# A change to a kernel

A Trainium2 kernel in Tile for eight cores. Each change is traced through the code before it is run; then its result is given, and at the end why.

## The reference

~~~python
import numpy as np
import jax
import jax.numpy as jnp
def _softmax(x, axis=-1):
    return jax.nn.softmax(x, axis=axis)
def _gelu(x):
    return jax.nn.gelu(x, approximate=True)
def _silu(x):
    return jax.nn.silu(x)
def _sigmoid(x):
    return jax.nn.sigmoid(x)
def _layernorm(x, axis=-1, eps=1e-05):
    m = jnp.mean(x, axis=axis, keepdims=True)
    v = jnp.var(x, axis=axis, keepdims=True)
    return (x - m) / jnp.sqrt(v + eps)
def _scatter_add(tgt, idx, src, axis=0):
    return tgt.at[idx].add(src)
def _segment_sum(src, seg, n):
    return jax.ops.segment_sum(src, seg, n)
kernel_name = 'mk_seq_postln_d1_jaxref_r8_19f16a'
def setup_float32(seed: int=0):
    np.random.seed(seed)
    _w = jnp.asarray
    def _L0_attn_setup():
        import jax, jax.numpy as jnp
        import numpy as np
        EMBED_DIM = 128
        key = jax.random.key(0)
        ks = jax.random.split(key, 9)
        B, S, D = (4, 512, EMBED_DIM)
        s = 1.0 / np.sqrt(D)
        inp = {'x': jax.random.normal(ks[0], (B, S, D), dtype=jnp.float32)}
        names = ['q', 'k', 'v', 'out']
        for i, n in enumerate(names):
            inp[f'w_{n}'] = jax.random.uniform(ks[1 + 2 * i], (D, D), jnp.float32, -s, s)
            inp[f'b_{n}'] = jax.random.uniform(ks[2 + 2 * i], (D,), jnp.float32, -s, s)
        return inp
    _L0_attn_in = _L0_attn_setup()
    def _L0_ffn_setup():
        import jax, jax.numpy as jnp
        import numpy as np
        IN_DIM = 128
        HIDDEN = 128
        OUT_DIM = 128
        NUM_EXPERTS = 16
        TOP_K = 2
        ROUTER_TEMP = 1.0
        LN_EPS = 1e-05
        def _layernorm(h, g, b):
            mu = jnp.mean(h, axis=-1, keepdims=True)
            var = jnp.mean(jnp.square(h - mu), axis=-1, keepdims=True)
            return (h - mu) * jax.lax.rsqrt(var + LN_EPS) * g + b
        key = jax.random.key(0)
        ks = jax.random.split(key, 8)
        s_in = 1.0 / np.sqrt(IN_DIM)
        s_h = 1.0 / np.sqrt(HIDDEN)
        x = jax.random.normal(ks[0], (4, 256, IN_DIM), dtype=jnp.float32)
        Wr = jax.random.uniform(ks[1], (IN_DIM, NUM_EXPERTS), jnp.float32, -s_in, s_in)
        br = jax.random.uniform(ks[2], (NUM_EXPERTS,), jnp.float32, -s_in, s_in)
        W1 = jax.random.uniform(ks[3], (NUM_EXPERTS, IN_DIM, HIDDEN), jnp.float32, -s_in, s_in)
        b1 = jax.random.uniform(ks[4], (NUM_EXPERTS, HIDDEN), jnp.float32, -s_in, s_in)
        g1 = jnp.ones((NUM_EXPERTS, HIDDEN), jnp.float32)
        be1 = jnp.zeros((NUM_EXPERTS, HIDDEN), jnp.float32)
        W2 = jax.random.uniform(ks[5], (NUM_EXPERTS, HIDDEN, OUT_DIM), jnp.float32, -s_h, s_h)
        b2 = jax.random.uniform(ks[6], (NUM_EXPERTS, OUT_DIM), jnp.float32, -s_h, s_h)
        return {'x': x, 'Wr': Wr, 'br': br, 'W1': W1, 'b1': b1, 'g1': g1, 'be1': be1, 'W2': W2, 'b2': b2}
    _L0_ffn_in = _L0_ffn_setup()
    _d = {'L0_attn_x': _L0_attn_in['x'], 'L0_attn_w_q': _L0_attn_in['w_q'], 'L0_attn_b_q': _L0_attn_in['b_q'], 'L0_attn_w_k': _L0_attn_in['w_k'], 'L0_attn_b_k': _L0_attn_in['b_k'], 'L0_attn_w_v': _L0_attn_in['w_v'], 'L0_attn_b_v': _L0_attn_in['b_v'], 'L0_attn_w_out': _L0_attn_in['w_out'], 'L0_attn_b_out': _L0_attn_in['b_out'], 'L0_ffn_Wr': _L0_ffn_in['Wr'], 'L0_ffn_br': _L0_ffn_in['br'], 'L0_ffn_W1': _L0_ffn_in['W1'], 'L0_ffn_b1': _L0_ffn_in['b1'], 'L0_ffn_g1': _L0_ffn_in['g1'], 'L0_ffn_be1': _L0_ffn_in['be1'], 'L0_ffn_W2': _L0_ffn_in['W2'], 'L0_ffn_b2': _L0_ffn_in['b2']}
    _x0 = _d['L0_attn_x']
    _d['L0_attn_x'] = jax.random.normal(jax.random.fold_in(jax.random.key(0), 1), (8, 1024, 128), dtype=_x0.dtype)
    del _x0
    return _d
def reference_float32(L0_attn_x, L0_attn_w_q, L0_attn_b_q, L0_attn_w_k, L0_attn_b_k, L0_attn_w_v, L0_attn_b_v, L0_attn_w_out, L0_attn_b_out, L0_ffn_Wr, L0_ffn_br, L0_ffn_W1, L0_ffn_b1, L0_ffn_g1, L0_ffn_be1, L0_ffn_W2, L0_ffn_b2):
    def _L0_attn_ref(x, w_q, b_q, w_k, b_k, w_v, b_v, w_out, b_out):
        import jax, jax.numpy as jnp
        import numpy as np
        EMBED_DIM = 128
        D = x.shape[-1]
        scaling = 1.0 / jnp.sqrt(jnp.asarray(D, x.dtype))
        q = jnp.einsum('bsd,ed->bse', x, w_q) + b_q
        k = jnp.einsum('bsd,ed->bse', x, w_k) + b_k
        v = jnp.einsum('bsd,ed->bse', x, w_v) + b_v
        scores = jnp.einsum('bqd,bkd->bqk', q, k) * scaling
        attn = jax.nn.softmax(scores, axis=-1)
        out = jnp.einsum('bqk,bkd->bqd', attn, v)
        return jnp.einsum('bsd,ed->bse', out, w_out) + b_out
    def _L0_ffn_ref(x, Wr, br, W1, b1, g1, be1, W2, b2):
        import jax, jax.numpy as jnp
        import numpy as np
        IN_DIM = 128
        HIDDEN = 128
        OUT_DIM = 128
        NUM_EXPERTS = 16
        TOP_K = 2
        ROUTER_TEMP = 1.0
        LN_EPS = 1e-05
        def _layernorm(h, g, b):
            mu = jnp.mean(h, axis=-1, keepdims=True)
            var = jnp.mean(jnp.square(h - mu), axis=-1, keepdims=True)
            return (h - mu) * jax.lax.rsqrt(var + LN_EPS) * g + b
        orig_shape = x.shape[:-1]
        x_flat = x.reshape(-1, x.shape[-1])
        logits = (x_flat @ Wr + br) / max(ROUTER_TEMP, 1e-06)
        probs = jax.nn.softmax(logits, axis=-1)
        topk_w, topk_idx = jax.lax.top_k(probs, TOP_K)
        topk_w = topk_w / jnp.clip(jnp.sum(topk_w, axis=-1, keepdims=True), 1e-09)
        h = jnp.einsum('nc,ech->neh', x_flat, W1) + b1
        h = _layernorm(h, g1, be1)
        h = jax.nn.gelu(h, approximate=False)
        expert_out = jnp.einsum('neh,eho->neo', h, W2) + b2
        sel = jnp.take_along_axis(expert_out, topk_idx[:, :, None], axis=1)
        y_flat = jnp.sum(sel * topk_w[:, :, None], axis=1)
        return y_flat.reshape(*orig_shape, y_flat.shape[-1])
    x = L0_attn_x
    x = _layernorm(x + _L0_attn_ref(x, L0_attn_w_q, L0_attn_b_q, L0_attn_w_k, L0_attn_b_k, L0_attn_w_v, L0_attn_b_v, L0_attn_w_out, L0_attn_b_out), axis=-1)
    x = _layernorm(x + _L0_ffn_ref(x, L0_ffn_Wr, L0_ffn_br, L0_ffn_W1, L0_ffn_b1, L0_ffn_g1, L0_ffn_be1, L0_ffn_W2, L0_ffn_b2), axis=-1)
    return x
_drawn_inputs = setup_float32
def setup_float32(seed=0):
    import zlib
    import numpy as np
    out = dict(_drawn_inputs(seed))
    spreads = {'L0_ffn_g1': (1.0, 0.2), 'L0_ffn_be1': (0.0, 0.292)}
    factors = {'L0_attn_b_q': 21.397, 'L0_attn_b_k': 64.0}
    for name, (base, spread) in spreads.items():
        noise = np.random.default_rng([zlib.crc32(name.encode()), seed]).standard_normal(out[name].shape)
        drawn = base * np.exp(spread * noise) if base else spread * noise
        out[name] = jnp.asarray(drawn.astype(out[name].dtype))
    for name, factor in factors.items():
        out[name] = (out[name] * factor).astype(out[name].dtype)
    return out
def setup_inputs():
    return {k: jnp.asarray(v).astype(jnp.bfloat16) for k, v in setup_float32(0).items()}
def reference(**inputs):
    out = reference_float32(**{k: v.astype(jnp.float32) for k, v in inputs.items()})
    return jax.tree.map(lambda v: v.astype(jnp.bfloat16), out)
~~~

## The kernel

This version passes the check below.

~~~python
import concourse.tile as tile
import concourse.bass as bass
from concourse import mybir
dt = mybir.dt
AF = mybir.ActivationFunctionType
ALU = mybir.AluOpType
AX = mybir.AxisListType
BF = dt.bfloat16
F32 = dt.float32
I32 = dt.int32
ISQ = 1.0 / (128.0 ** 0.5)
BETA = 0.25
def input_shard_spec():
    return {"L0_attn_x": (("core_a", "core_b", "hbm"), None, None)}
def kernel(tc, ins, outs):
    nc = tc.nc
    V, S, G, T = nc.vector, nc.scalar, nc.gpsimd, nc.tensor
    out = outs[0]
    PS = bass.MemoryType.PSUM
    with (
        tc.tile_pool(name="c", bufs=1) as c,
        tc.tile_pool(name="w", bufs=6) as wk,
        tc.tile_pool(name="ck", bufs=6) as ck,
        tc.tile_pool(name="s", bufs=6) as sm,
        tc.tile_pool(name="pq", bufs=5, space=PS) as pq,
        tc.tile_pool(name="ph", bufs=3, space=PS) as ph,
    ):
        ET = mybir.EngineType
        with tc.manual_schedule(engines={ET.PE, ET.Activation, ET.DVE, ET.Pool}):
            zero = c.tile([128, 512], BF, name="zero")
            V.memset(zero[:], 0.0)
            fb = ph.tile([128, 512], F32, name="h")
            for _ in range(8):
                T.matmul(fb[:], zero[:, 0:128], zero[:], start=True, stop=True)
            xb = c.tile([128, 8, 128], BF, name="xb")
            nc.sync.dma_start(out=xb[:], in_=ins["L0_attn_x"][0].rearrange("(p t) c -> p t c", t=8))
            wl = {}
            for n, e in (("k", S), ("q", S), ("v", nc.sync), ("out", S)):
                wl[n] = c.tile([128, 128], BF, name="w" + n)
                e.dma_start(out=wl[n][:], in_=ins["L0_attn_w_" + n][:, :])
            bq = c.tile([128, 1], BF, name="bq")
            nc.sync.dma_start(out=bq[:], in_=ins["L0_attn_b_q"][:].unsqueeze(1))
            wr = c.tile([128, 16], BF, name="wr")
            nc.sync.dma_start(out=wr[:], in_=ins["L0_ffn_Wr"][:, :])
            w1 = c.tile([128, 16, 128], BF, name="w1")
            nc.sync.dma_start(out=w1[:], in_=ins["L0_ffn_W1"][:].rearrange("e c h -> c e h"))
            bv = c.tile([128, 1], BF, name="bv")
            nc.sync.dma_start(out=bv[:], in_=ins["L0_attn_b_v"][:].unsqueeze(1))
            boc = c.tile([128, 1], BF, name="boc")
            nc.sync.dma_start(out=boc[:], in_=ins["L0_attn_b_out"][:].unsqueeze(1))
            w2 = c.tile([128, 16, 128], BF, name="w2")
            nc.sync.dma_start(out=w2[:], in_=ins["L0_ffn_W2"][:].rearrange("e h o -> h e o"))
            b1 = c.tile([16, 128], BF, name="b1")
            nc.sync.dma_start(out=b1[:], in_=ins["L0_ffn_b1"][:, :])
            be = c.tile([128, 128], BF, name="be")
            G.memset(be[:], 0.0)
            nc.sync.dma_start(out=be[0:16], in_=ins["L0_ffn_be1"][:, :])
            b2 = c.tile([128, 128], BF, name="b2")
            G.memset(b2[:], 0.0)
            nc.sync.dma_start(out=b2[0:16], in_=ins["L0_ffn_b2"][:, :])
            brb = c.tile([128, 16], BF, name="brb")
            nc.sync.dma_start(out=brb[:], in_=ins["L0_ffn_br"][:].partition_broadcast(128))
            gb = c.tile([128, 8, 128], BF, name="gb")
            gv = ins["L0_ffn_g1"][:].rearrange("(j two) h -> two j h", two=2)
            nc.sync.dma_start(out=gb[0:64], in_=gv[0].partition_broadcast(64))
            nc.sync.dma_start(out=gb[64:128], in_=gv[1].partition_broadcast(64))
            ir = c.tile([128, 128], dt.int16, name="ir")
            G.iota(ir[:], pattern=[[1, 128]], base=0, channel_multiplier=0)
            ipi = c.tile([128, 1], dt.int16, name="ipi")
            G.iota(ipi[:], pattern=[[0, 1]], base=0, channel_multiplier=1)
            ip = c.tile([128, 1], F32, name="ip")
            V.tensor_copy(ip[:], ipi[:])
            idn = c.tile([128, 128], BF, name="idn")
            V.tensor_scalar(idn[:], ir[:], ip[:], None, ALU.is_equal)
            Gc = c.tile([128, 144], BF, name="Gc")
            V.tensor_scalar(Gc[:, 0:128], idn[:], -1.0 / 128, None, ALU.add)
            cen = Gc[:, 0:128]
            tri = c.tile([128, 128], BF, name="tri")
            V.tensor_scalar(tri[:], ir[:], ip[:], None, ALU.is_ge)
            iA = c.tile([128, 40, 16], BF, name="iA")
            irb = ir[:, 0:40].unsqueeze(2).to_broadcast([128, 40, 16])
            V.tensor_scalar(iA[:], irb, 1.0, None, ALU.add)
            iB = c.tile([128, 40, 16], BF, name="iB")
            V.tensor_scalar(iB[:], irb, -1.0, 40.0, ALU.mult, ALU.add)
            b1s = c.tile([1, 128], BF, name="b1s")
            V.memset(b1s[:], 1.0 / (128 * BETA))
            nbeta = c.tile([128, 1], F32, name="nbeta")
            V.memset(nbeta[:], -BETA)
            Mall = c.tile([128, 8, 16], BF, name="Mall")
            one = c.tile([128, 128], BF, name="one")
            G.memset(one[:], 1.0)
            n40 = c.tile([128, 1], F32, name="n40")
            n24 = c.tile([128, 128], BF, name="n24")
            G.memset(n24[:], -24.0 / 128)
            xs2 = c.tile([128, 9], F32, name="xs2")
            uz = c.tile([128, 9], BF, name="uz")
            z4 = c.tile([128, 1], F32, name="z4")
            safe = c.tile([128, 1], F32, name="safe")
            fl = c.tile([128, 1], F32, name="fl")
            fi = c.tile([128, 1], I32, name="fi")
            evf = c.tile([128, 8, 1], F32, name="evf")
            WTs = []
            for h in range(2):
                WTs.append(c.tile([128, 4, 128], BF, name=f"WT{h}"))
                G.memset(WTs[h][:], 0.0)
            nh = c.tile([128, 16], F32, name="nh")
            G.memset(nh[:], -0.5)
            D = []
            for i in range(8):
                d = c.tile([128, 64, 16], BF, name=f"D{i}")
                dw = c.tile([128, 16, 64], BF, name=f"DW{i}")
                D.append((d, dw))
            def rsq_steps(v, n, E, y, scale=1.0 / 128):
                u = sm.tile([128, n], F32, name="rsu")
                return [
                    lambda: G.tensor_scalar(u[:], v, scale, 1e-5, ALU.mult, ALU.add),
                    lambda: G.tensor_tensor(y, u[:], nh[:, 0:n], ALU.pow),
                ]
            def weave(*lists):
                for k in range(max(len(x) for x in lists)):
                    for x in lists:
                        if k < len(x):
                            x[k]()
            def fill(ps, n):
                for _ in range(n):
                    T.matmul(ps, zero[:, 0:128], zero[:, 0:ps.shape[-1]], start=True, stop=True, skip_group_check=True)
            for i in range(8):
                dw = D[i][1]
                G.memset(dw[:, :, 40:64] if i % 2 == 0 else dw[:, :, 0:24], 0.0)
            ind = c.tile([128, 16, 64], BF, name="ind")
            V.tensor_copy(ind[:], idn[:, 0:16].unsqueeze(2).to_broadcast([128, 16, 64]))
            indf = ind[:].rearrange("p a b -> p (a b)")
            Va = c.tile([128, 8, 145], BF, name="Va")
            G.memset(Va[:, :, 144:145], 1.0)
            p0 = pq.tile([128, 512], F32, name="q")
            T.matmul(p0[:, 0:128], wl["q"][:], wl["k"][:], start=True, stop=True)
            T.matmul(p0[:, 128:129], wl["k"][:], bq[:], start=True, stop=True)
            T.matmul(p0[0:1, 256:384], bq[:], wl["k"][:], start=True, stop=True)
            Mb = c.tile([128, 128], BF, name="Mb")
            S.mul(Mb[:], p0[:, 0:128], ISQ)
            cr = c.tile([1, 128], BF, name="cr")
            S.mul(cr[:], p0[0:1, 256:384], ISQ / 8)
            cq = c.tile([128, 1], F32, name="cq")
            S.mul(cq[:], p0[:, 128:129], ISQ)
            jg = c.tile([128, 8, 128], BF, name="jg")
            V.tensor_tensor(jg[:], xb[:], xb[:], ALU.mult)
            V.tensor_reduce(xs2[:, 0:8], jg[:], AX.X, ALU.add)
            G.tensor_scalar(xs2[:, 0:8], xs2[:, 0:8], 64.0, 12800.0, ALU.add, ALU.min)
            G.tensor_scalar(xs2[:, 0:8], xs2[:, 0:8], 1.0 / 128, None, ALU.mult)
            for k in range(4):
                o = uz if k == 3 else xs2
                G.tensor_tensor(o[:, 0:8], xs2[:, 0:8], xs2[:, 0:8], ALU.mult)
            xTp = pq.tile([128, 8, 128], BF, name="q")
            for t in range(8):
                T.transpose(xTp[:, t], xb[:, t], idn[:])
            T.matmul(p0[:, 384:512], Mb[:], Mb[:], start=True, stop=False)
            T.matmul(p0[:, 384:512], cr[:], cr[:], start=False, stop=True)
            S.activation(p0[:, 0:128], p0[:, 384:512], AF.Square, accum_out=xs2[:, 8:9])
            S.activation(xs2[:, 8:9], xs2[:, 8:9], AF.Square)
            S.activation(uz[:, 8:9], xs2[:, 8:9], AF.Square)
            xT = c.tile([128, 8, 128], BF, name="xT")
            V.tensor_copy(xT[:, 0:4], xTp[:, 0:4])
            V.tensor_copy(xT[:, 4:8], xTp[:, 4:8])
            xTf = xT[:].rearrange("p a b -> p (a b)")
            qT = c.tile([128, 1024], BF, name="qT")
            for i in range(2):
                qp = pq.tile([128, 512], F32, name="q")
                T.matmul(qp[:], Mb[:], xTf[:, i * 512:(i + 1) * 512], start=True, stop=True)
                if i == 0:
                    S.activation(qT[:, 0:512], qp[:], AF.Identity, bias=cq[:])
                    kp = ph.tile([128, 512], F32, name="h")
                    for t in range(8):
                        T.matmul(kp[:, 0:1], one[:], uz[:, t:t + 1], start=(t == 0), stop=(t == 7))
                    T.matmul(kp[:, 1:2], one[:], uz[:, 8:9], start=True, stop=True)
                    V.tensor_scalar(z4[:], kp[:, 1:2], 1e-35, None, ALU.add)
                    V.tensor_scalar(safe[:], kp[:, 0:1], z4[:], (80.0 / 128) ** 16 / 128 ** 3, ALU.mult, ALU.is_le)
                else:
                    V.tensor_scalar(qT[:, 512:1024], qp[:], cq[:], safe[:], ALU.add, ALU.mult)
            PT = c.tile([128, 8, 1024], BF, name="PT")
            scn = [0]
            def scores(n):
                for _ in range(min(n, 16 - scn[0])):
                    k = scn[0]
                    scn[0] += 1
                    h, kb = k // 8, k % 8
                    sp = ph.tile([128, 512], F32, name="h")
                    T.matmul(sp[:], xT[:, kb], qT[:, h * 512:(h + 1) * 512], start=True, stop=True)
                    S.activation(PT[:, kb, h * 512:(h + 1) * 512], sp[:], AF.Exp, scale=1.0 if h else safe[:])
            w1c = c.tile([128, 16, 128], BF, name="w1c")
            wm1 = c.tile([128, 16], F32, name="wm1")
            f1 = c.tile([128, 16, 64], F32, name="wf1")
            f2 = c.tile([128, 16, 32], F32, name="wf2")
            f3 = c.tile([128, 16, 16], F32, name="wf3")
            def w1_sums():
                G.tensor_tensor(f1[:], w1[:, :, 0:64], w1[:, :, 64:128], ALU.add)
                G.tensor_tensor(f2[:], f1[:, :, 0:32], f1[:, :, 32:64], ALU.add)
                G.tensor_tensor(f3[:], f2[:, :, 0:16], f2[:, :, 16:32], ALU.add)
                V.tensor_reduce(wm1[:], f3[:], AX.X, ALU.add)
                bm = c.tile([16, 1], F32, name="bm1")
                bc = c.tile([16, 128], BF, name="b1c")
                V.tensor_reduce(bm[:], b1[:], AX.X, ALU.add)
                V.tensor_scalar(bm[:], bm[:], 1.0 / 128, None, ALU.mult)
                V.tensor_scalar(bc[:], b1[:], bm[:], None, ALU.subtract)
                nc.sync.dma_start(out=b1r[:], in_=bc[:])
                G.tensor_scalar(wm1[:], wm1[:], 1.0 / 128, None, ALU.mult)
            def w1_sub(*kk):
                if 0 in kk:
                    G.tensor_scalar(n40[:], safe[:], -1040.0, 1000.0, ALU.mult, ALU.add)
                for k in kk:
                    ks = slice(4 * k, 4 * k + 4)
                    G.tensor_tensor(w1h[:, ks], w1[:, ks], wm1[:, ks].unsqueeze(2).to_broadcast([128, 4, 128]), ALU.subtract)
            w1h = c.tile([128, 16, 128], BF, name="w1h")
            b1r = c.tile([1, 16, 128], BF, name="b1r")
            def centre_w1(k):
                ks = slice(4 * k, 4 * k + 4)
                wp = pq.tile([128, 4, 128], F32, name="q")
                T.matmul(wp[:], cen, w1h[:, ks], start=True, stop=False)
                T.matmul(wp[:], b1s[:], b1r[:, ks], start=False, stop=True)
                S.copy(w1c[:, ks], wp[:])
            scores(3)
            p1 = pq.tile([128, 512], F32, name="q")
            T.matmul(p1[:, 0:16], cen, wr[:], start=True, stop=True)
            V.tensor_copy(Gc[:, 128:144], p1[:, 0:16])
            wrl = c.tile([128, 16], BF, name="wrl")
            V.tensor_tensor(wrl[:], p1[:, 0:16], Gc[:, 128:144], ALU.subtract)
            scores(1)
            p2 = pq.tile([128, 512], F32, name="q")
            T.matmul(p2[:, 0:144], wl["out"][:], Gc[:], start=True, stop=True)
            wo2 = c.tile([128, 144], BF, name="wo2")
            V.tensor_copy(wo2[:], p2[:, 0:144])
            scores(1)
            p3 = pq.tile([128, 512], F32, name="q")
            T.matmul(p3[:, 0:144], wl["v"][:], wo2[:], start=True, stop=True)
            T.matmul(p3[:, 144:288], bv[:].to_broadcast([128, 128]), wo2[:], start=True, stop=False)
            T.matmul(p3[:, 144:288], boc[:].to_broadcast([128, 128]), Gc[:], start=False, stop=True)
            Ua = c.tile([128, 144], BF, name="Ua")
            V.tensor_copy(Ua[:], p3[:, 0:144])
            bo = c.tile([128, 144], F32, name="bo")
            V.tensor_copy(bo[:], p3[:, 144:288])
            scores(1)
            for h in range(3):
                n = (3, 3, 2)[h]
                vp = pq.tile([128, 512], F32, name="q")
                for i in range(n):
                    T.matmul(vp[:, i * 144:(i + 1) * 144], xT[:, 3 * h + i], Ua[:], start=True, stop=True)
                V.tensor_tensor(Va[:, 3 * h:3 * h + n, 0:144], vp[:, 0:n * 144].rearrange("p (a b) -> p a b", b=144),
                                bo[:].unsqueeze(1).to_broadcast([128, n, 144]), ALU.add)
                scores(1)
            xc = c.tile([128, 8, 144], F32, name="xc")
            for h in range(3):
                n = (3, 3, 2)[h]
                rp = pq.tile([128, 512], F32, name="q")
                for i in range(n):
                    T.matmul(rp[:, i * 144:(i + 1) * 144], xT[:, 3 * h + i], Gc[:], start=True, stop=True)
                    T.matmul(rp[:, i * 144 + 128:(i + 1) * 144], xT[:, 3 * h + i], wrl[:], start=False, stop=True,
                             skip_group_check=True)
                V.tensor_copy(xc[:, 3 * h:3 * h + n], rp[:, 0:n * 144].rearrange("p (a b) -> p a b", b=144))
            br = c.tile([128, 16], F32, name="br")
            V.scalar_tensor_tensor(br[:], ir[:, 0:16], -1e-6, brb[:], ALU.mult, ALU.add)
            x1 = c.tile([128, 8, 128], BF, name="x1")
            R = [dict() for _ in range(4)]
            A = [dict() for _ in range(2)]
            def av_tile(h, i, sc=False):
                if i == 0:
                    A[h]["za"] = wk.tile([128, 4, 144], F32, name="za", bufs=2)
                    A[h]["ri"] = sm.tile([128, 4], F32, name="ri")
                    A[h]["vs"] = sm.tile([128, 4], F32, name="vs")
                av = pq.tile([128, 512], F32, name="q")
                t = 4 * h + i
                o = 0
                for kb in range(8):
                    T.matmul(av[:, o:o + 145], PT[:, kb, t * 128:(t + 1) * 128], Va[:, kb], start=(kb == 0), stop=(kb == 7))
                    if kb == 3 and sc:
                        scores(1)
                if sc:
                    scores(1)
                A[h][i] = av
            def av_z(h, i):
                za, ri, vs, av = A[h]["za"], A[h]["ri"], A[h]["vs"], A[h][i]
                t = 4 * h + i
                o = 0
                jk = wk.tile([128, 128], BF, name="jv")
                return [
                    lambda: V.reciprocal(ri[:, i:i + 1], av[:, o + 144:o + 145]),
                    lambda: V.scalar_tensor_tensor(za[:, i], av[:, o:o + 144], ri[:, i:i + 1], xc[:, t], ALU.mult, ALU.add),
                    lambda: V.tensor_tensor_reduce(jk[:], za[:, i, 0:128], za[:, i, 0:128], 1.0, 0.0, ALU.mult, ALU.add,
                                                   vs[:, i:i + 1]),
                ]
            def rt_n(h):
                A[h]["rs"] = sm.tile([128, 4], F32, name="rs")
                return rsq_steps(A[h]["vs"][:], 4, V, A[h]["rs"][:])
            def rt_l(h, nf=0):
                za, rs = A[h]["za"], A[h]["rs"]
                l = sm.tile([128, 4, 16], F32, name="l")
                m8 = sm.tile([128, 4, 8], F32, name="m8")
                M = Mall[:, 4 * h:4 * h + 4]
                def xn(i):
                    V.tensor_scalar(x1[:, 4 * h + i], za[:, i, 0:128], rs[:, i:i + 1], BETA, ALU.mult, ALU.add)
                V.tensor_tensor(l[:], za[:, :, 128:144], rs[:].unsqueeze(2).to_broadcast([128, 4, 16]), ALU.mult)
                xn(0)
                V.tensor_tensor(l[:], l[:], br[:].unsqueeze(1).to_broadcast([128, 4, 16]), ALU.add)
                xn(1)
                for i in range(4):
                    V.max(m8[:, i], l[:, i])
                xn(2)
                V.tensor_tensor(M, l[:], m8[:, :, 1:2].to_broadcast([128, 4, 16]), ALU.is_ge)
                cp = pq.tile([128, 512], F32, name="q")
                fill(cp[:], nf)
                T.matmul(cp[:, 0:64], tri[:], M.rearrange("p a b -> p (a b)"), start=True, stop=True)
                xn(3)
                ex = sm.tile([128, 4, 16], F32, name="ex")
                V.tensor_tensor(ex[:], l[:], m8[:, :, 0:1].to_broadcast([128, 4, 16]), ALU.subtract)
                S.activation(ex[:], ex[:], AF.Exp)
                if h:
                    S.activation(jg[0:1, 0, 0:1], jg[0:1, 0, 0:1], AF.Gelu)
                pm = sm.tile([128, 4, 16], BF, name="pm")
                V.tensor_tensor(pm[:], cp[:, 0:64].rearrange("p (a b) -> p a b", a=4), M, ALU.mult)
                A[h].update(M=M, ex=ex, pm=pm)
                for g in (2 * h, 2 * h + 1):
                    R[g]["dd"] = [D[2 * g], D[2 * g + 1]]
            def win(i):
                return slice(0, 40) if i % 2 == 0 else slice(24, 64)
            def rt_d(h, i):
                io = iA if i % 2 == 0 else iB
                V.tensor_tensor(D[4 * h + i][0][:, win(i)], io[:], A[h]["pm"][:, i].unsqueeze(1).to_broadcast([128, 40, 16]),
                                ALU.is_equal)
            def rt_w(h):
                ex, M = A[h]["ex"], A[h]["M"]
                zs = sm.tile([128, 4], F32, name="zs")
                W = sm.tile([128, 4, 16], BF, name="W")
                A[h]["W"] = W
                for g in (2 * h, 2 * h + 1):
                    R[g]["W"] = W[:, 2 * (g % 2):2 * (g % 2) + 2]
                return [
                    lambda: V.tensor_tensor(ex[:], ex[:], M, ALU.mult),
                    lambda: V.tensor_reduce(zs[:], ex[:], AX.X, ALU.add),
                    lambda: V.tensor_scalar(zs[:], zs[:], 1e-9, None, ALU.max),
                    lambda: V.reciprocal(zs[:], zs[:]),
                    lambda: V.tensor_tensor(W[:], ex[:], zs[:].unsqueeze(2).to_broadcast([128, 4, 16]), ALU.mult),
                ]
            def rt_wt(h):
                wt = pq.tile([16, 4, 128], BF, name="q")
                for i in range(4):
                    T.transpose(wt[:, i], A[h]["W"][:, i], idn[:])
                WT = WTs[h]
                S.copy(WT[0:16], wt[:])
                R[2 * h]["WT"] = WT[:, 0:2]
                R[2 * h + 1]["WT"] = WT[:, 2:4]
            def rt_dw(h, i, E=G):
                d, dw = D[4 * h + i]
                E.tensor_tensor(dw[:, :, win(i)], d[:, win(i)].rearrange("p s e -> p e s"),
                                A[h]["W"][:, i].unsqueeze(2).to_broadcast([128, 16, 40]), ALU.mult)
            def ct(g):
                th = []
                for i in range(2):
                    cps = pq.tile([128, 8, 128], BF, name="q")
                    dwf = R[g]["dd"][i][1][:].rearrange("p a b -> p (a b)")
                    for j in range(8):
                        T.transpose(cps[:, j], dwf[:, j * 128:(j + 1) * 128], idn[:])
                    C = ck.tile([128, 8, 128], BF, name="C")
                    R[g]["C%d" % i] = C
                    if True:
                        th.append(lambda C=C, cps=cps: V.tensor_copy(C[:], cps[:]))
                return th
            def check():
                k = pq.tile([128, 512], F32, name="q")
                Mv = Mall[:].rearrange("p (g i) e -> p i g e", i=2)
                T.matmul(k[:, 0:128], one[:], Mall[:].rearrange("p a b -> p (a b)"), start=True, stop=True)
                for i in range(2):
                    T.matmul(k[:, 128:192], one[:], Mv[:, i], start=(i == 0), stop=False)
                T.matmul(k[:, 128:192], n24[:], one[:, 0:64], start=False, stop=True)
                jk = wk.tile([128, 192], BF, name="jf", bufs=1)
                S.activation(jk[:], k[:, 0:192], AF.Relu, bias=n40[:], accum_out=fl[:])
                cc.remote_dma_broadcast_einops(evf[:], fl[:], remote_sem=cc.sems[4], repeat="R p f -> S p R f")
                cc.wait_inc(cc.sems[4], 16, acquire=[evf[:]])
            def anyflag():
                G.tensor_tensor(fs[:, 0:4], evf[:, 0:4, 0], evf[:, 4:8, 0], ALU.add)
                G.tensor_tensor(fs[:, 0:2], fs[:, 0:2], fs[:, 2:4], ALU.add)
                G.tensor_tensor(fs[:, 0:1], fs[:, 0:1], fs[:, 1:2], ALU.add)
                G.tensor_scalar(fi[:], fs[:, 0:1], 0.5, None, ALU.is_gt)
            fs = c.tile([128, 4], F32, name="fs")
            os = x1
            evs = c.tile([128, 8, 1024], BF, name="evs")
            def slow():
                gT = c.tile([128, 16], BF, name="gT")
                bT = c.tile([128, 16], BF, name="bT")
                for d, n in ((gT, "g1"), (bT, "be1")):
                    nc.sync.dma_start(out=d[:], in_=ins["L0_ffn_" + n][:, :].rearrange("e h -> h e"))
                gF = c.tile([128, 16], F32, name="gF")
                bF = c.tile([128, 16], F32, name="bF")
                V.tensor_copy(gF[:], gT[:])
                V.tensor_copy(bF[:], bT[:])
                with tc.For_i(0, 8, 1) as t:
                    P = wk.tile([128, 1024], BF, name="sP", bufs=1)
                    mx = sm.tile([128, 3], F32, name="smx", bufs=1)
                    sp = []
                    for i in range(2):
                        sp.append(ph.tile([128, 512], F32, name="h"))
                        T.matmul(sp[i][:], qT[:, bass.ds(t * 128, 128)], xTf[:, i * 512:(i + 1) * 512], start=True, stop=True)
                        V.tensor_reduce(mx[:, i:i + 1], sp[i][:], AX.X, ALU.max)
                    V.tensor_tensor(mx[:, 2:3], mx[:, 0:1], mx[:, 1:2], ALU.max)
                    V.tensor_scalar(mx[:, 2:3], mx[:, 2:3], -1.0, None, ALU.mult)
                    for i in range(2):
                        S.activation(P[:, i * 512:(i + 1) * 512], sp[i][:], AF.Exp, bias=mx[:, 2:3])
                    pp = pq.tile([128, 8, 128], BF, name="q")
                    for kb in range(8):
                        T.transpose(pp[:, kb], P[:, kb * 128:(kb + 1) * 128], idn[:])
                    Pt = wk.tile([128, 8, 128], BF, name="sPt", bufs=1)
                    V.tensor_copy(Pt[:], pp[:])
                    av = pq.tile([128, 512], F32, name="q")
                    for kb in range(8):
                        T.matmul(av[:, 0:145], Pt[:, kb], Va[:, kb], start=(kb == 0), stop=(kb == 7))
                    z = wk.tile([128, 144], F32, name="sz", bufs=1)
                    q = sm.tile([128, 4], F32, name="sq", bufs=1)
                    jk = wk.tile([128, 128], F32, name="sjk", bufs=1)
                    V.reciprocal(q[:, 0:1], av[:, 144:145])
                    V.scalar_tensor_tensor(z[:], av[:, 0:144], q[:, 0:1], xc[:, bass.ds(t, 1)].rearrange("p a b -> p (a b)"),
                                           ALU.mult, ALU.add)
                    V.tensor_tensor_reduce(jk[:], z[:, 0:128], z[:, 0:128], 1.0, 0.0, ALU.mult, ALU.add, q[:, 1:2])
                    weave(rsq_steps(q[:, 1:2], 1, V, q[:, 2:3]))
                    y1 = wk.tile([128, 128], BF, name="sy", bufs=1)
                    V.tensor_scalar(y1[:], z[:, 0:128], q[:, 2:3], BETA, ALU.mult, ALU.add)
                    l = sm.tile([128, 16], F32, name="sl", bufs=1)
                    m8 = sm.tile([128, 8], F32, name="sm8", bufs=1)
                    M = sm.tile([128, 16], F32, name="sM", bufs=1)
                    W = sm.tile([128, 16], F32, name="sW", bufs=1)
                    Wb = sm.tile([128, 16], BF, name="sWb", bufs=1)
                    V.scalar_tensor_tensor(l[:], z[:, 128:144], q[:, 2:3], br[:], ALU.mult, ALU.add)
                    V.max(m8[:], l[:])
                    V.tensor_scalar(M[:], l[:], m8[:, 1:2], None, ALU.is_ge)
                    V.tensor_scalar(l[:], l[:], m8[:, 0:1], None, ALU.subtract)
                    S.activation(W[:], l[:], AF.Exp)
                    V.tensor_tensor(W[:], W[:], M[:], ALU.mult)
                    V.tensor_reduce(q[:, 3:4], W[:], AX.X, ALU.add)
                    V.tensor_scalar(q[:, 3:4], q[:, 3:4], 1e-9, None, ALU.max)
                    V.reciprocal(q[:, 3:4], q[:, 3:4])
                    V.tensor_scalar(W[:], W[:], q[:, 3:4], None, ALU.mult)
                    V.tensor_copy(Wb[:], W[:])
                    tp = pq.tile([128, 2, 128], BF, name="q")
                    T.transpose(tp[:, 0], y1[:], idn[:])
                    T.transpose(tp[0:16, 1], Wb[:], idn[:])
                    yT = wk.tile([128, 128], BF, name="syT", bufs=1)
                    WT = wk.tile([16, 128], BF, name="sWT", bufs=1)
                    V.tensor_copy(yT[:], tp[:, 0])
                    V.tensor_copy(WT[:], tp[0:16, 1])
                    ac = pq.tile([128, 512], F32, name="q")
                    T.matmul(ac[:, 0:128], idn[:], y1[:], start=True, stop=False)
                    T.matmul(ac[:, 0:128], WT[:], b2[0:16], start=False, stop=True)
                    acc = wk.tile([128, 128], F32, name="sac", bufs=1)
                    V.tensor_copy(acc[:], ac[:, 0:128])
                    hs = PT[:, 0:4].rearrange("p a b -> p (a b)").bitcast(F32).rearrange("p (a b) -> p a b", a=16)
                    hb = w1h
                    hv = sm.tile([128, 2, 16], F32, name="shv", bufs=1)
                    for j in range(4):
                        hp = pq.tile([128, 4, 128], F32, name="q")
                        T.matmul(hp[:], yT[:], w1c[:, 4 * j:4 * j + 4], start=True, stop=True)
                        V.tensor_copy(hs[:, 4 * j:4 * j + 4], hp[:])
                    for e in range(16):
                        V.tensor_tensor_reduce(jk[:], hs[:, e], hs[:, e], 1.0, 0.0, ALU.mult, ALU.add, hv[:, 0, e:e + 1])
                    weave(rsq_steps(hv[:, 0], 16, V, hv[:, 1]))
                    V.tensor_tensor(hb[:], hs, hv[:, 1].unsqueeze(2).to_broadcast([128, 16, 128]), ALU.mult)
                    ag = w1
                    for j in range(2):
                        up = pq.tile([128, 8, 128], BF, name="q")
                        for e in range(8):
                            T.transpose(up[:, e], hb[:, 8 * j + e], idn[:])
                        for e in range(8 * j, 8 * j + 8):
                            S.activation(ag[:, e], up[:, e - 8 * j], AF.Gelu, bias=bF[:, e:e + 1], scale=gF[:, e:e + 1])
                    for j in range(4):
                        yp = pq.tile([128, 4, 128], F32, name="q")
                        for e in range(4):
                            T.matmul(yp[:, e], ag[:, 4 * j + e], w2[:, 4 * j + e], start=True, stop=True)
                        for e in range(4):
                            V.scalar_tensor_tensor(acc[:], yp[:, e], W[:, 4 * j + e:4 * j + e + 1], acc[:], ALU.mult, ALU.add)
                    st = sm.tile([128, 6], F32, name="sst", bufs=1)
                    mv = sm.tile([128, 3], F32, name="smv", bufs=1)
                    V.bn_stats(st[:], acc[:])
                    V.bn_aggr(mv[:, 0:2], st[:])
                    weave(rsq_steps(mv[:, 1:2], 1, V, mv[:, 2:3], 1.0))
                    V.tensor_scalar(os[:, bass.ds(t, 1)].rearrange("p a b -> p (a b)"), acc[:], mv[:, 0:1], mv[:, 2:3],
                                    ALU.subtract, ALU.mult)
                cc.remote_dma_broadcast_einops(evs[:], os[:].rearrange("p a b -> p (a b)"), remote_sem=cc.sems[5],
                                               repeat="R p f -> S p R f")
                cc.wait_inc(cc.sems[5], 16, acquire=[evs[:]])
                nc.sync.dma_start(out=out[:, :, :].rearrange("r (p t) c -> p r (t c)", t=8), in_=evs[:])
            U8 = [dict() for _ in range(8)]
            def dis(u):
                g, hb = u // 2, u % 2
                dd = R[g]["dd"]
                e = slice(8 * hb, 8 * hb + 8)
                xp = pq.tile([128, 8, 64], F32, name="q")
                T.matmul(xp[:, :, 0:40], x1[:, 2 * g], dd[0][0][:, 0:40, e].rearrange("p s e -> p e s"), start=True, stop=True)
                T.matmul(xp[:, :, 24:64], x1[:, 2 * g + 1], dd[1][0][:, 24:64, e].rearrange("p s e -> p e s"), start=False, stop=True,
                         skip_group_check=True)
                xg = wk.tile([128, 8, 64], BF, name="xg")
                if u == 5:
                    V.tensor_copy(xg[:], xp[:])
                else:
                    S.copy(xg[:], xp[:])
                U8[u]["xg"] = xg
            def first(u, nf=0):
                hb = u % 2
                xg = U8[u]["xg"]
                hp = ph.tile([128, 4, 128], F32, name="h")
                fill(hp[:].rearrange("p a b -> p (a b)"), nf)
                for j in range(4):
                    for q in range(2):
                        T.matmul(hp[64 * q:64 * q + 64, j], xg[:, 2 * j + q], w1c[:, 8 * hb + 2 * j + q], start=True,
                                 stop=True, tile_position=(0, 64 * q), skip_group_check=True)
                hv = sm.tile([128, 4], F32, name="hv")
                for j in range(4):
                    jk = wk.tile([128, 128], BF, name="jk")
                    S.activation(jk[:], hp[:, j], AF.Square, accum_out=hv[:, j:j + 1])
                U8[u]["hv"] = hv
                U8[u]["hp"] = hp
            def newton(u):
                U8[u]["hr"] = sm.tile([128, 4], F32, name="hr")
                return rsq_steps(U8[u]["hv"][:], 4, V, U8[u]["hr"][:])
            def norm(u):
                hb = u % 2
                hn = wk.tile([128, 4, 128], BF, name="hn", bufs=3)
                hg = wk.tile([128, 4, 128], BF, name="hg")
                U8[u]["hg"] = hg
                return [
                    lambda: V.tensor_tensor(hn[:], U8[u]["hp"][:], U8[u]["hr"][:].unsqueeze(2).to_broadcast([128, 4, 128]),
                                            ALU.mult),
                    lambda: V.tensor_tensor(hg[:], hn[:], gb[:, 4 * hb:4 * hb + 4], ALU.mult),
                ]
            def act(u, nf=0):
                hb = u % 2
                hg = U8[u]["hg"]
                up = pq.tile([128, 512], F32, name="q")
                fill(up[:], nf)
                T.matmul(up[:], be[:], indf[:, hb * 512:(hb + 1) * 512], start=True, stop=True)
                for j in range(4):
                    T.matmul(up[:, j * 128:(j + 1) * 128], hg[:, j], idn[:], start=False, stop=True, skip_group_check=True)
                ag = wk.tile([128, 512], BF, name="ag")
                S.activation(ag[:], up[:], AF.Gelu)
                U8[u]["ag"] = ag
            def second(u, nf=0):
                g, hb = u // 2, u % 2
                ag = U8[u]["ag"]
                yp = pq.tile([128, 4, 128], F32, name="q")
                fill(yp[:].rearrange("p a b -> p (a b)"), nf)
                for j in range(4):
                    for q in range(2):
                        T.matmul(yp[64 * q:64 * q + 64, j], ag[:, (2 * j + q) * 64:(2 * j + q + 1) * 64],
                                 w2[:, 8 * hb + 2 * j + q], start=True, stop=True, tile_position=(0, 64 * q),
                                 skip_group_check=True)
                yg = wk.tile([128, 4, 128], BF, name="yg")
                S.copy(yg[:], yp[:])
                R[g]["yg%d" % hb] = yg
            def fin(g, nf=0):
                st = sm.tile([128, 2, 6], F32, name="st")
                mv = sm.tile([128, 2, 2], F32, name="mv")
                op = pq.tile([128, 512], F32, name="q")
                th = []
                fill(op[:], nf)
                for i in range(2):
                    o = op[:, i * 128:(i + 1) * 128]
                    T.matmul(o, idn[:], x1[:, 2 * g + i], start=True, stop=False)
                    T.matmul(o, R[g]["WT"][:, i], b2[:], start=False, stop=False)
                    for j in range(8):
                        T.matmul(o, R[g]["C%d" % i][:, j], R[g]["yg%d" % (j // 4)][:, j % 4], start=False, stop=(j == 7))
                    th.append(lambda i=i, o=o: V.bn_stats(st[:, i], o))
                for i in range(2):
                    th.append(lambda i=i: V.bn_aggr(mv[:, i], st[:, i]))
                R[g]["fin"] = (op, mv)
                return th
            def fnewton(g):
                R[g]["r2"] = sm.tile([128, 2], F32, name="r2")
                return rsq_steps(R[g]["fin"][1][:, :, 1], 2, V, R[g]["r2"][:], 1.0)
            def send(g):
                op, mv = R[g]["fin"]
                r2 = R[g]["r2"]
                osb = wk.tile([128, 2, 128], BF, name="osb")
                for i in range(2):
                    V.tensor_scalar(osb[:, i], op[:, i * 128:(i + 1) * 128], mv[:, i, 0:1], r2[:, i:i + 1], ALU.subtract,
                                    ALU.mult)
                cc.remote_dma_broadcast_einops(ev[g][:], osb[:].rearrange("p a b -> p (a b)"), remote_sem=cc.sems[g],
                                               repeat="R p f -> S p R f")
                cc.wait_inc(cc.sems[g], 16, acquire=[ev[g][:]])
                nc.sync.dma_start(out=out[:, :, :].rearrange("r (p t) c -> p r t c", t=8)[:, :, 2 * g:2 * g + 2],
                                  in_=ev[g][:].rearrange("p r (t c) -> p r t c", t=2))
            ev = [c.tile([128, 8, 256], BF, name=f"ev{g}") for g in range(4)]
            with tc.collective(replica_groups=[list(range(8))], shared_outs=[e[:] for e in ev] + [evf[:], evs[:]], sems=6) as cc:
                for i in range(4):
                    av_tile(0, i, sc=(scn[0] < 16))
                    weave(av_z(0, i))
                    if i == 0:
                        w1_sums()
                        w1_sub(0, 1)
                scores(16 - scn[0])
                weave(rt_n(0))
                w1_sub(2, 3)
                av_tile(1, 0)
                av_tile(1, 1)
                centre_w1(0)
                centre_w1(1)
                av_tile(1, 2)
                av_tile(1, 3)
                weave(av_z(1, 0), av_z(1, 1))
                rt_l(0)
                rt_d(0, 0)
                rt_d(0, 1)
                centre_w1(2)
                centre_w1(3)
                dis(0)
                dis(1)
                weave(rt_w(0), av_z(1, 2), av_z(1, 3))
                weave(rt_n(1))
                first(0)
                first(1)
                rt_d(0, 2)
                rt_d(0, 3)
                rt_l(1)
                weave(newton(0))
                weave(newton(1))
                rt_dw(0, 1)
                weave(norm(0))
                dis(2)
                dis(3)
                weave(norm(1))
                rt_d(1, 0)
                rt_d(1, 1)
                rt_dw(0, 0, V)
                weave(rt_w(1))
                for u in range(8):
                    if u < 6:
                        first(u + 2)
                        weave(newton(u + 2))
                    act(u)
                    if u % 2 == 0 and u >= 2:
                        send(u // 2 - 2) if u >= 4 else None
                    if u:
                        second(u - 1)
                    if u in (1, 3, 4, 6):
                        weave(ct(u // 2))
                    if u < 4:
                        dis(u + 4)
                    if u == 4:
                        check()
                    if u == 1:
                        rt_wt(0)
                    if u == 2:
                        rt_wt(1)
                    if u == 0:
                        rt_dw(0, 3)
                        rt_d(1, 2)
                        rt_d(1, 3)
                    if u == 1:
                        rt_dw(0, 2, V)
                        rt_dw(1, 1)
                    if u == 2:
                        rt_dw(1, 0, V)
                        rt_dw(1, 3)
                    if u == 3:
                        rt_dw(1, 2, V)
                    if u < 6:
                        weave(norm(u + 2))
                    if u % 2 == 1 and u >= 3:
                        weave(fin(u // 2 - 1))
                        weave(fnewton(u // 2 - 1))
                anyflag()
                second(7)
                send(2)
                weave(fin(3))
                weave(fnewton(3))
                send(3)
                flag = nc.values_load(fi[0:1, 0:1], min_val=0, max_val=1)
                with tc.If(flag > 0):
                    slow()
~~~

## The check

Each version is built for the chip and then run in the instruction-level simulator with its race detector on. The run must end, and the outputs must be finite and agree with the reference within bounds. A version can fail by a data race, a semaphore race, a deadlock, NaN or inf, wrong values, a read of memory that it has not written, or a refusal by the build. The simulator fills memory that was never written with NaN and refuses most reads of bytes that still belong to an earlier tile. Tile gives a tile its slot at its first write; tiles of one tag take their slots in the order in which the code first writes them, while other ready work may be reordered; a deadlock over slots is found when the kernel is built.

## Change 1, to the kernel above

~~~diff
--- before.py
+++ after.py
@@ -173,7 +173,7 @@
                         T.matmul(kp[:, 0:1], one[:], uz[:, t:t + 1], start=(t == 0), stop=(t == 7))
                     T.matmul(kp[:, 1:2], one[:], uz[:, 8:9], start=True, stop=True)
                     V.tensor_scalar(z4[:], kp[:, 1:2], 1e-35, None, ALU.add)
-                    V.tensor_scalar(safe[:], kp[:, 0:1], z4[:], (80.0 / 128) ** 16 / 128 ** 3, ALU.mult, ALU.is_le)
+                    V.tensor_scalar(safe[:], kp[:, 0:1], z4[:], (20.0 / 128) ** 16 / 128 ** 3, ALU.mult, ALU.is_le)
                 else:
                     V.tensor_scalar(qT[:, 512:1024], qp[:], cq[:], safe[:], ALU.add, ALU.mult)
             PT = c.tile([128, 8, 1024], BF, name="PT")
~~~

### Trace

1. One hunk, one constant. In `V.tensor_scalar(safe[:], kp[:, 0:1], z4[:], ..., ALU.mult, ALU.is_le)` the immediate goes from `(80/128)**16/128**3` to `(20/128)**16/128**3`. Shapes, tags, banks, semaphores and engine stay; only the value in `safe` [128,1] can change.

2. New immediate: ln(20/128) = -1.856, times 16 is -29.70; 1/128³ takes off 14.56; e^-44.26 ≈ 6.0e-20. The old one is 4^16 ≈ 4.3e9 times larger, 2.6e-10. Both are normal fp32 numbers, so the instruction is legal and does not underflow.

3. Which side do the drawn inputs fall on? `xs2[:, 0:8]` holds (|x|²+64)/128, and four squarings make its 16th power. |x|² is near 128 with spread 16, so 1.5^16 ≈ 657 is a typical term, and the spread raises the mean by about 2.2. `T.matmul(kp[:, 0:1], one[:], uz[:, t:t + 1], ...)` over t=0..7 adds 1024 tokens: about 1.5e6.

4. The other factor: `Mb` entries have variance 128/384²/128 ≈ 6.8e-6. `cr` is wk^T bq times ISQ/8; |bq| ≈ 12.4 after the factor 21.397, so |cr| ≈ 0.079. G = Mb^T Mb + cr^T cr. A row's sum of squares averages about 2.7e-6; two squarings give its 4th power, and the sum over 128 rows is about 1e-20. The added 1e-35 does not matter.

5. The product is about 1.5e-14. It is below 2.6e-10, so the old version had `safe` = 1. It exceeds 6e-20 by about 2.5e5, so the new one has `safe` = 0 on every core. As a score bound this is about 43: below 80, above 20. The estimate errors are far smaller than that margin.

6. Does zero bring NaN to the fast path? `AF.Exp, scale=1.0 if h else safe[:]` gives exp(0)=1 for h=0, and the second half of `qT` is (qp+cq)*0 = 0, also exp(0)=1. The denominators are 1024, so `reciprocal` is finite. Finite, but attention is uniform there.

7. Is the fallback taken? `n40` = -1040*0+1000 = 1000, so `AF.Relu, bias=n40[:]` is positive in every column and `fl` is large. `evf` gathers all eight flags, `anyflag` gives `fi` = 1, and every core enters `slow()` together. So its broadcast on `cc.sems[5]` has all eight senders, and the wait for 16 is matched on each core.

8. Does `slow()` restore the right answer? It reads `qT[:, bass.ds(t * 128, 128)]` for t=0..7. For t=0, columns 0..127 were written by `S.activation(qT[:, 0:512], qp[:], AF.Identity, bias=cq[:])`, unscaled: right. t=3 ends at column 511: right. For t=4, columns 512..639 came from `V.tensor_scalar(qT[:, 512:1024], qp[:], cq[:], safe[:], ALU.add, ALU.mult)`: zeros. t=7 likewise. No line in `slow()` recomputes `qT`.

9. Consequence for t=4..7: scores are 0, `mx` is 0, `P` is 1 everywhere and `av` is the plain mean over keys. The true scores have a spread near 0.7, largely from `cq`. The lost attention shift is about 0.7 in norm before the two projections and about 0.24 after, some 0.02 per element against unit scale. Router logits move by about 0.012, enough to flip the second expert in a few percent of these tokens, with errors there of a few tenths.

10. Other reads in `slow()`: `Va`, `xc`, `w1c`, `w2`, `b2`, `br` are written before. `hs` overlays `PT`, `hb` is `w1h`, `ag` is `w1`, each last read by fast code that precedes in program order; none is needed again with its old value. `os` is `x1`, fully rewritten over t=0..7. The second write of `out` follows the sends in program order, and Tile carries that dependency. No NaN source or unwritten read appears.

11. Finding: the new constant certainly sends these inputs to the fallback, and half of the tokens then use zeroed queries. Half of every core's output rows lose the dependence on the query and on `b_q`. The remaining doubt is size: the shift is modest and the exact bounds are not printed, though the enlarged `b_q` should make its loss visible. The forecast is finite but wrong values, with a pass through loose bounds second.

Verdict before the run: it gives wrong values (chance of passing: 23 in 100).

### Result

The version gave wrong values.

~~~text
AssertionError: relative error 3.567121e-02 > 2e-2
assert 0.0356712083592487 < 0.02
~~~

## Trying a fix

Step 8 found this fault: `safe` = 0 zeroes `qT[:, 512:1024]`, which `slow()` reads for t=4..7. The message's relative error 3.567121e-02 exceeds 2e-2. The repair must keep `qT` unscaled and apply `safe` in the `AF.Exp` instead.

~~~diff
--- before.py
+++ after.py
@@ -176,5 +176,5 @@
                     V.tensor_scalar(safe[:], kp[:, 0:1], z4[:], (20.0 / 128) ** 16 / 128 ** 3, ALU.mult, ALU.is_le)
                 else:
-                    V.tensor_scalar(qT[:, 512:1024], qp[:], cq[:], safe[:], ALU.add, ALU.mult)
+                    V.tensor_scalar(qT[:, 512:1024], qp[:], cq[:], None, ALU.add)
             PT = c.tile([128, 8, 1024], BF, name="PT")
             scn = [0]
@@ -186,5 +186,5 @@
                     sp = ph.tile([128, 512], F32, name="h")
                     T.matmul(sp[:], xT[:, kb], qT[:, h * 512:(h + 1) * 512], start=True, stop=True)
-                    S.activation(PT[:, kb, h * 512:(h + 1) * 512], sp[:], AF.Exp, scale=1.0 if h else safe[:])
+                    S.activation(PT[:, kb, h * 512:(h + 1) * 512], sp[:], AF.Exp, scale=safe[:])
             w1c = c.tile([128, 16, 128], BF, name="w1c")
             wm1 = c.tile([128, 16], F32, name="wm1")
~~~

Both halves of `qT` now hold real queries, so `slow()` sees the right scores for t=0..7. The fast path still gets exp(0)=1 in both halves, since finite scores times `safe` = 0 are 0. `safe` is written before any call of `scores`, and no count or tile changes. The remaining risk is a second error in `slow()` or bf16 rounding that flips the router near ties; its arithmetic matches the reference, so a pass is likely. Chance of passing: 88 in 100.

The patched version passed the check.

The run confirms that the fallback is accurate enough once `qT` stays unscaled; the patched version was not run on a chip. The patch cures the fault and keeps the constant. Neither hunk was tested alone; these inputs barely exercise the second, which keeps the guard on large scores. "The repair must keep `qT` unscaled" is too strong: a separate unscaled copy, read by `slow()`, would also serve.

## Why change 1 failed

The rule comes from the code: a fallback must not depend on the true value of an operand that its own guard has masked. Before the change, the limit of 2.6e-10 kept `safe` at 1, so the multiply left `qT` intact and `safe` did not force the fallback. By the same lines, that kernel's fallback has this fault for any input beyond its bound (not run). A chip would be harmed too: this is plain arithmetic, with no ordering involved (not run).

The trace in hindsight. The forecast of the trace was right, and step 8 decided it. Steps 2 to 5 recount: 6.0e-20 for the new limit, 4^16 ≈ 4.3e9 between the limits, about 1.5e-14 for the product and a bound near 43.

Step 9 rested on estimates: the shift of 0.24 after the projections recounts, but the share of flipped experts is a guess that the message does not test. Step 11 left open whether the error would exceed the unprinted bound; the first run settled that. Step 10 named no second fault, and the patched version, which still takes the fallback by the same arithmetic, agrees with it.

To carry over. When a change moves the threshold of a guard, work out which side the test inputs now fall on, then check every operand of the fallback for a value that the guard's own flag has already scaled or zeroed.
